# A change to a kernel

A Trainium2 kernel in raw Bass. Each change is traced through the code before it is run; then its result is given, and at the end why.

## The inputs

From the reference program:

~~~python
kernel_name = 'mk_conv_preact_d2_conv_nchw512_361ed1'
~~~

The reference program's inputs, by name, type and shape:

~~~text
x: float32 [8, 512, 32, 32]
L0_conv_Wqkv: float32 [512, 1536]
L0_conv_bqkv: float32 [1536]
L0_conv_Wout: float32 [512, 512]
L0_conv_bout: float32 [512]
L1_conv_ln_w: float32 [512]
L1_conv_ln_b: float32 [512]
L1_conv_wq: float32 [8, 64, 64]
L1_conv_wk: float32 [8, 64, 64]
L1_conv_wv: float32 [8, 64, 64]
L1_conv_w_out: float32 [512, 512]
L1_conv_b_out: float32 [512]
L1_conv_off_dw_w: float32 [64, 1, 6, 6]
L1_conv_off_dw_b: float32 [64]
L1_conv_off_pw_w: float32 [2, 64]
L1_conv_cpb_w1: float32 [128, 2]
L1_conv_cpb_b1: float32 [128]
L1_conv_cpb_w2: float32 [128, 128]
L1_conv_cpb_b2: float32 [128]
L1_conv_cpb_w3: float32 [1, 128]
L1_conv_cpb_b3: float32 [1]
~~~

## The kernel

This version passes the check below. Parts that the changes do not touch are left out, as marked.

~~~python
from contextlib import ExitStack
import concourse.bass as bass
from concourse import mybir
ALU = mybir.AluOpType
ACT = mybir.ActivationFunctionType
F32 = mybir.dt.float32
F32R = mybir.dt.float32r
BF16 = mybir.dt.bfloat16
AX = mybir.AxisListType
P = 128
B, C, HW = 8, 512, 1024
CT = C // P
# ... lines 13 to 19 left out
PXT = HW // P
# ... lines 21 to 62 left out
def build(nc, x, wqkv, bqk, bv, wo0, bo0, lnw, lnb, lnwt, lnbt, wqT, wkT, wvT, woT, bo1, dww, dwb, pwT,
          w1T, b1, w2T, b2, w3c, b3, c_ident, c_gavg, c_gxy, c_grid, out):
    with ExitStack() as ctx:
# ... lines 66 to 92 left out
        GAVG = sb("group_average", [P, P])
# ... lines 94 to 96 left out
        AT_QK = SBUF_END - 32768
# ... lines 98 to 107 left out
        X = at("x_image", [P, CT, HW], AT_QK)
# ... lines 109 to 134 left out
        OT_ALL = OT[:].rearrange("p t q -> p (t q)")
# ... lines 136 to 138 left out
        E = OT_ALL[0:64, 2048:3584].bitcast(BF16).rearrange("p (b c) -> p b c", b=6)
# ... lines 140 to 147 left out
        GST = sb("channel_stats", [P, CT, 2])
        GSS = sb("group_stats", [P, CT, 2])
# ... lines 150 to 161 left out
        RB = sb("recips_b", [P, 2, 256])
        T4 = sb("conv_sums", [P, 256])
        TG = sb("conv_gelu", [P, CT, 64])
        OFF = sb("offsets", [64, 16])
        VXY = sb("vgrid", [64, 16])
        IXY = sb("sample_xy", [64, 16])
        WT = sb("pixel_weights_T", [P, PXT, CT, 32])
        KV = sb("sampled", [P, CT, 64])
        KZR = sb("k_blocks", [P, CT * WIN * 8 + 16])
        KZ = KZR[:, 0:CT * WIN * 8].rearrange("p (t u e) -> p t u e", t=CT, u=WIN)
        VZ = sb("v_blocks", [P, CT, P])
        FP = sb("log_parts", [64, 3, P], BF16)
        FR = sb("log_rest", [64, P])
        SM = sb("sim", [P, PXT * CT, 8])
        SMX = sb("sim_max", [P, 64])
        SMS = sb("sim_sum", [P, 64])
        PS = ctx.enter_context(nc.psum_tensor("banks", [P, 8, 512], F32))
        BIG = PS[:, 0:4].rearrange("p (r s) n -> p r (s n)", r=2)
        TB = PS[:, 4:6]
# ... lines 181 to 186 stand in the diff
        rc_dram = nc.dram_tensor("recips_dram", [2, 4, P], F32).ap()
        wqk_dram = nc.dram_tensor("wqk_split", [PAIRS, 2, P, 2, CT, P], F32).ap()
        wv_dram = nc.dram_tensor("wv_split", [P, 2, CT, C], F32).ap()
        x2_dram = nc.dram_tensor("x2_dram", [B, P, CT, HW], F32).ap()
        zeroed = sem("zeroed")
        w_in = sem("w_in")
        w1_out = sem("w1_out")
        w1_in = sem("w1_in")
        w1_split = sem("w1_split")
        w_ready = sem("w_ready")
        full = [sem("ring_full0"), sem("ring_full1")]
        free = [sem("ring_free0"), sem("ring_free1")]
        x_in = sem("x_in")
        gn_in = sem("gn_in")
        gn_sum = sem("gn_sum")
        gn_var = sem("gn_var")
        gn_rstd = sem("gn_rstd")
        xn = sem("xn")
        xh_done = sem("xh_done")
# ... lines 206 to 252 left out
        kz_done = sem("kz_done")
# ... lines 254 to 261 left out
        e_done = sem("e_done")
# ... lines 263 to 280 left out
        dve_step = sem("dve_step")
# ... lines 282 to 295 left out
        def wait_after(eng, s, count):
            if count > 0:
                eng.wait_ge(s, count)
# ... lines 299 to 309 left out
        def rows_landed(eng, count):
            for part in range(2):
                eng.wait_ge(rows_in[part], 192 * count)
        def h2_bank(c):
            return (TB[:, 0], TB[:, 1], MB)[c % 3]
        block = ctx.enter_context(nc.Block())
        @block.sync
        def _(sp):
            loads = [(W[:, :, 2 * C:3 * C], wqkv.rearrange("(t p) n -> p t n", p=P)[:, :, 2 * C:3 * C]),
# ... lines 319 to 323 left out
                     (IDENT[:], c_ident), (GAVG[:], c_gavg), (GXY[:], c_gxy), (GRID[:], c_grid)]
# ... lines 325 to 327 left out
            sp.dma_start(X[:], x[0].rearrange("(t p) n -> p t n", p=P)).then_inc(x_in, 16)
            for dst, src in loads:
                sp.dma_start(dst, src).then_inc(w_in, 16)
            sp.wait_ge(zeroed, 1)
            padded = [(W3Z[:, 31:32], w3c)]
            for h in range(2):
                rows = slice(64 * h, 64 * h + 64)
                padded.append((PWZ[rows, 2 * h:2 * h + 2], pwT))
                for dst, src in ((WQB, wqT), (WKB, wkT), (WVB, wvT)):
                    padded.append((dst[rows, :, rows], src.rearrange("(t h) i o -> h i t o", h=2)[h]))
            for dst, src in padded:
                sp.dma_start(dst, src).then_inc(w_in, 16)
# ... lines 340 to 354 left out
            for w, src in enumerate((WQS, WKS)):
                sp.dma_start(wqk_dram[:, w].rearrange("c p h t m -> p c (h t m)"),
                             src[:].rearrange("p c h t m -> p c (h t m)").bitcast(F32)).then_inc(split_out, 16)
# ... lines 358 to 361 left out
                    sp.wait_ge(piece_full, (i - 1) * MAXES + (10 if c == 0 else 12))
                elif c in (2, 3):
                    wait_full(sp, ("q" if c == 2 else "k", 0, i))
                elif c >= 4:
                    sp.wait_ge(piece_full, i * MAXES + (c - 4) * 2 + 2)
                sp.dma_start(WQ[:, g % 2].bitcast(F32), wqk_dram[c // 2, c % 2]).then_inc(wq_in[g % 2], 16)
            load_wq(0, 0)
            load_wq(1, 0)
            load_wq(2, 0)
            load_wq(3, 0)
            def recips_around(u, i):
                b, k = u % 2, u // 2
                sp.wait_ge(rc_done, i * OUTS + u + 1)
                sp.dma_start(rc_dram[b].rearrange("m q -> q m"), RC[:, b], allow_slow_non_contiguous=True)\
                    .then_inc(rc_out[b], 16)
                sp.wait_ge(rc_out[b], i * 128 + 16 * k + 16)
                wait_after(sp, ot_done, i * OUTS + u - 1)
                for h in range(2):
                    sp.dma_start(RB[D * h:D * h + D, b],
# ... lines 381 to 387 stand in the diff
                    sp.dma_start(rows_dram[0:6, s].rearrange("b (o n) -> o b n", n=C), E[s:64:PTS]).then_inc(rows_out, 16)
            def load_rows(j):
                sp.wait_ge(rows_out, (j + 1) * 16 * PTS)
                for part, cols in enumerate((slice(0, FIRST_ROWS), slice(FIRST_ROWS, WIN * C))):
                    for s in range(4):
                        for d in range(3):
                            sp.dma_start(RR[32 * s + ROWS * d:32 * s + ROWS * d + ROWS, cols], rows_dram[:, s, cols])\
                                .then_inc(rows_in[part], 16)
            def load_residual(j):
                sp.wait_ge(x2_out, 64 * (j + 1))
                for t in range(CT):
                    sp.dma_start(XR[:, t], x2_dram[j, :, t]).then_inc(xr_in[t], 16)
            def load_wo1(j):
                sp.wait_ge(l3_done, j * WIN + WIN)
                sp.dma_start(WO1, woT.rearrange("(t p) n -> p t n", p=P)).then_inc(wo1_in, 16)
            def store(j):
                yj = out[j].rearrange("(t p) n -> p t n", p=P)
                for t in range(CT):
                    if t < 2:
                        wait_emptied(sp, ("o1", t, j))
                    else:
                        sp.wait_ge(o1c_done if t == 2 else o1d_done, j + 1)
                    sp.dma_start(yj[:, t], XR[:, t]).then_inc(y_out, 16)
# ... lines 411 to 417 stand in the diff
                    if i + 1 < B:
                        if u in (9, 11):
                            load_wq(u // 2 - 4, i + 1)
                        if u == 10:
                            wait_full(sp, ("s", 47, i))
                            sp.dma_start(X[:], x[i + 1].rearrange("(t p) n -> p t n", p=P)).then_inc(x_in, 16)
                        if u == 12 and i:
                            sp.wait_ge(kvt_full, 2 * i)
                            sp.dma_start(WV[:].bitcast(F32), wv_dram).then_inc(wv_in, 16)
                sp.wait_ge(av_full, i * OUTS + OUTS)
                sp.dma_start(WO0, wo0.rearrange("(t p) n -> p t n", p=P)).then_inc(wo0_in, 16)
                for t in range(CT):
                    sp.dma_start(XR[:, t], x[i].rearrange("(t p) n -> p t n", p=P)[:, t]).then_inc(xr_in[t], 16)
                for t in range(CT):
                    wait_emptied(sp, ("o0", t, i))
                    if t == CT - 1 and i:
                        load_rows(i - 1)
                    sp.dma_start(x2_dram[i, :, t], X2[:, t]).then_inc(x2_out, 16)
                if i:
# ... lines 437 to 451 left out
        def _(pool):
            n_steps = [0]
            def link(ins):
                n_steps[0] += 1
                ins.then_inc(pool_step, 1)
                pool.wait_ge(pool_step, n_steps[0])
            def rstd(dst, src, n, ready, done, k):
                pool.wait_ge(ready, k)
                pool.tensor_tensor(dst, src, NEGHALF[:, 0:n], ALU.pow).then_inc(done, 1)
            link(pool.memset(NEGHALF[:], -0.5))
            rstd(GRS[:], GVE[:], CT, gn_var, gn_rstd, 1)
            for i in range(B):
                if i + 1 < B:
                    rstd(GRS[:], GVE[:], CT, gn_var, gn_rstd, 2 * i + 2)
                rstd(GRS[:], GVE[:], CT, gn_var, gn_rstd, min(2 * i + 3, 2 * B))
# ... lines 467 to 473 left out
                for r in range(PXT):
                    ins = pool.tensor_tensor(XP[:, r], XP[:, r], LNW[:], ALU.mult)
                link(ins)
                for r in range(PXT):
                    ins = pool.tensor_tensor(XP[:, r], XP[:, r], LNB[:], ALU.add)
# ... lines 479 to 482 left out
        def _(pe):
            def project(name, weights, n0, moving, dst=None):
                if dst is None:
                    wait_free(pe, name)
                    dst = slot(name)
                for n in range(2):
                    for k in range(CT):
                        mm = pe.matmul(dst[:, 512 * n:512 * n + 512], weights[:, k, n0:n0 + P],
# ... lines 491 to 494 left out
            def project_halves(dst, w, c, ks):
                for k in ks:
                    for a, half in ((0, XH), (0, XL), (1, XH)):
                        mm = pe.matmul(dst, WQ[:, w, a, k], half[:, k, c:c + 512], start=(k == 0 and a == 0 and half is XH),
# ... lines 499 to 538 left out
            def value_product(u, half, i):
                p = u // 4
                if half == 0:
                    pe.wait_ge(t_free[0], i * STEPS + 2 * u + 2)
                    pe.wait_ge(t_free[1], i * STEPS + 2 * u + 2)
                    wait_after(pe, ot_done, i * OUTS + u)
                    if u == 0 and i:
                        pe.wait_ge(off_done, i)
                for kt in range(4 * half, 4 * half + 4):
                    for h in range(2):
                        hc = (2 * p + h) * D
                        mm = pe.matmul(OB[D * h:D * h + D, 0:256], V[:, kt, hc:hc + D], PT[:, u % 2, h, kt],
                                       start=(kt == 0), stop=(kt == KT - 1))
                if half == 1:
                    mm.then_inc(av_full, 1)
            def piece(n, i):
                p, which, half = piece_of(n)
                w, c = which // 2, 512 * (which % 2)
                if half == 0:
                    pe.wait_ge(wq_in[w], 16 * (PAIRS * i + p + 1))
                    wait_after(pe, piece_free, (i * 3 + p - 1) * PIECES + which)
                    if n == 0 and i >= 2:
                        pe.wait_ge(o1c_done, i - 1)
# ... lines 562 to 572 stand in the diff
                    if i >= 2:
                        pe.wait_ge(wv_in, 16 * (i - 1))
                wait_free(pe, ("v", n, i))
                for s in range(2):
                    tt = 2 * n + s
                    for k in range(CT):
                        for half, a in ((XH, 0), (XH, 1), (XL, 0)):
                            mm = pe.matmul(slot(("v", n, i))[:, 512 * s:512 * s + 512], half[:, k, P * tt:P * tt + P],
                                           WV[:, a, k], start=(k == 0 and half is XH and a == 0),
                                           stop=(k == CT - 1 and half is XL))
                filled(mm, ("v", n, i))
            def offsets(j):
                pe.wait_ge(gelu_done, j + 1)
                if j >= 1:
                    pe.wait_ge(o1c_done, j)
                for t in range(CT):
                    mm = pe.matmul(OB[0:64, 4 * t:4 * t + 4], TG[:, t], PWZ[:], start=(t == 0), stop=True,
                                   skip_group_check=True)
                mm.then_inc(off_full, 1)
            def turn_weights(j):
# ... lines 593 to 595 left out
                for t in range(CT):
                    mm = pe.transpose(MB[:, P * t:P * t + P], PW[:, P * t:P * t + P], IDENT[:])
                mm.then_inc(pw_turned, 1)
            def sample(f, j):
                pe.wait_ge(wt_done, j + 1)
                pe.wait_ge(xp_affine, j + 1)
                wait_after(pe, kv_done, 2 * j + f)
                for r in range(4):
                    for t in range(CT):
                        mm = pe.matmul(MB[32 * t:32 * t + 32, P * r:P * r + P], WT[:, 4 * f + r, t],
                                       XP[:, 4 * f + r, P * t:P * t + P], start=(r == 0), stop=True,
                                       skip_group_check=True)
                mm.then_inc(kvt_full, 1)
            def turn_rows():
                for r in range(4):
                    mm = pe.transpose(MB[:, P * r:P * r + P], PW[:, P * r:P * r + P], IDENT[:])
                return mm
            def turn_sampled(f, j):
                pe.wait_ge(kvt_done, 2 * j + f + 1)
                turn_rows().then_inc(kv_full, 1)
            def sampled_keys(j):
                pe.wait_ge(kv_done, 2 * j + 2)
                for t in range(CT):
                    mm = pe.matmul(MB[:, 64 * t:64 * t + 64], WKB[:, t], KV[:, t],
                                   start=(t == 0), stop=True, skip_group_check=True)
                mm.then_inc(kp_full, 1)
# ... lines 622 to 629 stand in the diff
                        mm = pe.matmul(MB[32 * t:32 * t + 32, P * r:P * r + P], KZR[:, c0:c0 + 32],
                                       A[:, t, P * (4 * f + r):P * (4 * f + r) + P], start=(r == 0), stop=True,
                                       skip_group_check=True)
                mm.then_inc(simt_full, 1)
            def turn_similarities(f, j):
                pe.wait_ge(simt_done, 2 * j + f + 1)
                turn_rows().then_inc(sim_full, 1)
            def sampled_values(j):
                pe.wait_ge(sim_done, 2 * j + 2)
                for t in range(CT):
                    mm = pe.matmul(MB[0:64, P * t:P * t + P], KV[:, t], WVB[:, t],
                                   start=(t == 0), stop=True, skip_group_check=True)
                mm.then_inc(vp_full, 1)
            def pixels(i):
                pe.wait_ge(gnorm_dve, i + 1)
                pe.wait_ge(gnorm_act, i + 1)
                for n in range(4):
                    wait_free(pe, ("tp", n, i))
                    for s in range(2):
                        for t in range(CT):
# ... lines 650 to 668 left out
            def mlp(j):
# ... lines 670 to 692 left out
                def mlp3(v):
                    for w in range(2):
                        pe.wait_ge(h2_done[w], j * UNITS + 2 * v + 2)
                    for s in range(4):
                        mm = pe.matmul(OB[32 * s:32 * s + 32, :], W3Z[:, 31 - v:63 - v],
                                       H2[:, (2 * v + s // 2) % 4, 512 * (s % 2):512 * (s % 2) + 512],
                                       start=(v == 0), stop=(v == WIN - 1), skip_group_check=True)
# ... lines 700 to 731 left out
            def apply_values(j):
                for t in range(CT):
                    wait_emptied(pe, ("at", t, j))
                    wait_free(pe, ("av", t, j))
                    for n in range(2):
                        mm = pe.matmul(slot(("av", t, j))[:, 512 * n:512 * n + 512], VZ[:, t],
                                       AT[:, t, 512 * n:512 * n + 512], start=True, stop=True)
                    filled(mm, ("av", t, j))
                for t in range(CT):
                    wait_emptied(pe, ("av", t, j))
                pe.wait_ge(wo1_in, 16 * (j + 1))
            def output(t, j):
                if t < 2:
                    project(("o1", t, j), WO1, P * t, OL)
                elif t == 2:
                    project(None, WO1, P * t, OL, OM_ALL).then_inc(o1c_full, 1)
                else:
                    pe.wait_ge(bs_done, j + 1)
                    project(None, WO1, P * t, OL, TB_ALL).then_inc(o1d_full, 1)
# ... lines 751 to 757 stand in the diff
                values(n, 0)
            first_pair(0, 0)
            first_pair(1, 0)
            scores(0, 0)
            for i in range(B):
                piece(0, i)
                for n in range(STEPS):
                    if n + 1 < STEPS:
                        scores(n + 1, i)
                    turn(n, 0, i)
                    if n >= 2:
                        value_product(n // 2 - 1, n % 2, i)
                    if i + 1 < B and n == STEPS - 1:
                        values(0, i + 1)
                    if i and n == 25:
# ... lines 773 to 781 stand in the diff
                        turn_similarities(1, i - 1)
                    turn(n, 1, i)
                    if piece_of(n + 1) and (n + 1) % KT != KT - 1:
                        piece(n + 1, i)
                    if piece_of(n + 2) and (n + 2) % KT == KT - 1:
                        piece(n + 2, i)
                    if i and n == 1:
                        offsets(i - 1)
                    if i and n == 23:
                        turn_weights(i - 1)
                    if i and n == 24:
                        sample(0, i - 1)
                    if i and n == 25:
# ... lines 795 to 800 stand in the diff
                        similarities(1, i - 1)
                    if i and n == 30:
                        sampled_values(i - 1)
                for half in range(2):
                    value_product(OUTS - 1, half, i)
                if i + 1 < B:
                    values(1, i + 1)
                pe.wait_ge(ot_done, i * OUTS + OUTS)
                pe.wait_ge(wo0_in, 16 * (i + 1))
                for t in range(CT):
# ... lines 811 to 817 stand in the diff
                if i:
                    mlp(i - 1)
                else:
                    first_pair(0, 1)
                    first_pair(1, 1)
                channels(i)
                if i:
                    turn_bias(i - 1)
                queries(i)
                if i:
                    if i + 1 < B:
                        first_pair(0, i + 1)
                    attend(i - 1)
                    if i + 1 < B:
                        first_pair(1, i + 1)
                    apply_values(i - 1)
                    for t in range(3):
                        output(t, i - 1)
                if i + 1 < B:
# ... lines 837 to 857 left out
        def _(act):
            def high(name, part, first, i, done):
                wait_full(act, (name, 0, i))
                act.activation(QK[:, 0, part], slot((name, 0, i)), ACT.Identity,
                               bias=BQK[:, first:first + 1]).then_inc(done, 1)
            def high_piece(n, i):
# ... lines 864 to 866 left out
                act.activation(QK[:, p % 2, 2 * (which // 2), c:c + 512], MB, ACT.Identity,
# ... lines 868 to 890 left out
            def tanh(j):
                act.wait_ge(off_full, j + 1)
                act.activation(OFF[:], OB[0:64, 0:16], ACT.Tanh).then_inc(off_done, 1)
            def keep_sampled(f, j):
                act.wait_ge(kvt_full, 2 * j + f + 1)
                act.activation(PW[:], MB, ACT.Copy).then_inc(kvt_done, 1)
            def keep_similarities(f, j):
                act.wait_ge(simt_full, 2 * j + f + 1)
                act.activation(PW[:], MB, ACT.Copy).then_inc(simt_done, 1)
# ... lines 900 to 929 left out
            def bias_rows(j):
                act.wait_ge(l3_done, j * WIN + WIN)
                act.activation(BSR, OB, ACT.Identity, bias=B3[:, 0:1]).then_inc(bsr_done, 1)
# ... lines 933 to 949 left out
            def x_high(t, i):
                act.wait_ge(xn, i * CT + t + 1)
                act.activation(XH[:, t], X[:, t], ACT.Copy).then_inc(xh_done, 1)
# ... lines 953 to 959 left out
            for t in range(CT):
                for w, dst in enumerate((WQS, WKS)):
                    act.activation(dst[:, :, 0, t], W[:, t, C * w:C * w + C].rearrange("p (c m) -> p c m", m=P),
# ... lines 963 to 1038 left out
        def _(dve):
# ... lines 1040 to 1044 left out
            def link(ins):
                n_steps[0] += 1
                ins.then_inc(dve_step, 1)
                dve.wait_ge(dve_step, n_steps[0])
# ... lines 1049 to 1054 left out
            link(dve.tensor_copy(WB1P[:, 0], WB1[:]))
            link(dve.tensor_tensor(WB1R[:], WB1[:], WB1P[:, 0], ALU.subtract))
            link(dve.tensor_copy(WB1P[:, 1], WB1R[:]))
            link(dve.tensor_tensor(WB1[:], WB1R[:], WB1P[:, 1], ALU.subtract))
            dve.tensor_copy(WB1P[:, 2], WB1[:]).then_inc(w1_split, 1)
            link(dve.tensor_copy(W2H[:], W2[:]))
            dve.tensor_tensor(W2L[:], W2[:], W2H[:].bitcast(F32), ALU.subtract).then_inc(w_ready, 1)
            def split_values():
                for t in range(2):
                    dve.wait_ge(v_split_hi, t + 1)
                    dve.tensor_tensor(WV[:, 1, 2 * t:2 * t + 2], W[:, 2 * t:2 * t + 2, 2 * C:3 * C],
                                      WV[:, 0, 2 * t:2 * t + 2].bitcast(F32), ALU.subtract).then_inc(v_split, 1)
            def split_keys():
                for t in range(CT):
                    for w, dst in enumerate((WQS, WKS)):
                        dve.wait_ge(qk_split_hi, 2 * t + w + 1)
                        dve.tensor_tensor(dst[:, :, 1, t], W[:, t, C * w:C * w + C].rearrange("p (c m) -> p c m", m=P),
                                          dst[:, :, 0, t].bitcast(F32), ALU.subtract).then_inc(qk_split, 1)
            def group_parts(src, t):
                for s in range(2):
                    ins = dve.bn_stats(BNS[:, t, s], src[:, t, 512 * s:512 * s + 512])
                return ins
            def group_channels(last):
                link(last)
                dve.memset(PAUSE[:], 0.0)
                for t in range(CT):
                    ins = dve.bn_aggr(GST[:, t], BNS[:, t].rearrange("p s e -> p (s e)"))
# ... lines 1082 to 1090 stand in the diff
            def normalise(t):
                dve.tensor_scalar(X[:, t], X[:, t], GSS[:, t, 0:1], GRS[:, t:t + 1], ALU.subtract, ALU.mult)\
                    .then_inc(xn, 1)
            def x_low(t, i):
                dve.wait_ge(xh_done, i * CT + t + 1)
                dve.tensor_tensor(XL[:, t], X[:, t], XH[:, t].bitcast(F32), ALU.subtract).then_inc(xl_done, 1)
            def add_value_bias(n, i):
                wait_full(dve, ("v", n, i))
                if n == 0 and i:
                    dve.wait_ge(av_full, i * OUTS)
                freed(dve.tensor_tensor(V[:, 2 * n:2 * n + 2], slot(("v", n, i)).rearrange("p (s c) -> p s c", s=2),
                                        VB[:].unsqueeze(1).broadcast_to([P, 2, C]), ALU.add), ("v", n, i))
            def low(name, part, first_b, i, hi):
                dve.wait_ge(hi, i + 1)
                wait_full(dve, (name, 0, i))
                freed(dve.scalar_tensor_tensor(out=QK[:, 0, part + 1], in0=slot((name, 0, i)),
                                               scalar=BQK[:, first_b:first_b + 1],
                                               in1=QK[:, 0, part].bitcast(F32),
                                               op0=ALU.add, op1=ALU.subtract), (name, 0, i))
            def low_piece(n, i):
                p, which, _ = piece_of(n)
                c, first_b, part = 512 * (which % 2), 4 * (which // 2), 2 * (which // 2)
                dve.wait_ge(piece_hi, (i * 3 + p - 1) * PIECES + which + 1)
                dve.scalar_tensor_tensor(out=QK[:, p % 2, part + 1, c:c + 512], in0=MB,
                                         scalar=BQK[:, first_b + p:first_b + p + 1],
                                         in1=QK[:, p % 2, part, c:c + 512].bitcast(F32),
                                         op0=ALU.add, op1=ALU.subtract).then_inc(piece_free, 1)
            def row_max(m, i):
                wait_full(dve, ("s", m, i))
                dve.tensor_reduce(NM[:, m:m + 1], slot(("s", m, i)), AX.X, ALU.max, negate=True).then_inc(mx, 1)
# ... lines 1121 to 1135 left out
            def outputs(u, i):
# ... lines 1137 to 1140 left out
                dve.tensor_tensor(OT[:, u // 4, 256 * (u % 4):256 * (u % 4) + 256], OB[:, 0:256], RB[:, u % 2],
                                  ALU.mult).then_inc(ot_done, 1)
            def residual(t, i):
                wait_full(dve, ("o0", t, i))
                dve.wait_ge(xr_in[t], x_loads(i))
                ins = dve.scalar_tensor_tensor(out=X2[:, t], in0=slot(("o0", t, i)), scalar=BO0[:, t:t + 1],
# ... lines 1147 to 1149 left out
            def window(t, i):
                for a in range(4):
                    ins = dve.tensor_scalar(windowed(A[:, t])[:, a], raster(X2[:, t])[:, a], GSS[:, t, 0:1],
# ... lines 1153 to 1158 left out
            def row_means(after):
                dve.wait_ge(dve_step, after)
# ... lines 1161 to 1163 left out
                link(ins)
# ... lines 1165 to 1173 left out
            def convolve(n, i):
# ... lines 1175 to 1178 left out
                link(dve.tensor_tensor(prod, q, w.unsqueeze(1).broadcast_to([P, 64, 5, 5]), ALU.mult))
                ins = dve.tensor_reduce(T4[:].rearrange("p (u o) -> p u o", o=4)[:, :, n],
                                        PROD.rearrange("p (u e) -> p u e", e=25), AX.X, ALU.add)
                if n == 3:
                    ins.then_inc(conv_done, 1)
                else:
                    link(ins)
            grid = GRID[:].rearrange("p (a b) -> p a b", a=2)
            def sample_points(j):
                dve.wait_ge(off_done, j + 1)
                link(dve.scalar_tensor_tensor(out=VXY[:], in0=OFF[:], scalar=4.0, in1=GXY[:], op0=ALU.mult, op1=ALU.add))
                link(dve.tensor_scalar(VXY[:], VXY[:], 2.0, 1.0, ALU.mult, ALU.subtract))
                link(dve.tensor_scalar(IXY[:], VXY[:], 1.0, 8.0, ALU.add, ALU.mult))
                link(dve.tensor_scalar(IXY[:], IXY[:], 1.0, 0.5, ALU.subtract, ALU.mult))
            def log_inputs(j):
                pos = LNI[:, 0].rearrange("p (a b) -> p a b", b=8)
                link(dve.tensor_tensor(pos, grid[:, 1:2].broadcast_to([64, 16, 8]),
                                       VXY[:].unsqueeze(2).broadcast_to([64, 16, 8]), ALU.subtract))
                link(dve.tensor_scalar(LNI[:, 1], LNI[:, 0], -1.0, 0.0, ALU.mult, ALU.max))
                dve.tensor_scalar(LNI[:, 0], LNI[:, 0], 0.0, None, ALU.max).then_inc(log_in, 1)
            def hats(j):
                link(dve.tensor_tensor(HAT[:], grid[:, 0:1].broadcast_to([64, 16, 8]),
                                       IXY[:].unsqueeze(2).broadcast_to([64, 16, 8]), ALU.subtract))
                link(dve.scalar_tensor_tensor(out=HAT[:], in0=HAT[:], scalar=-1.0, in1=HAT[:], op0=ALU.mult, op1=ALU.max))
                link(dve.tensor_scalar(HAT[:], HAT[:], -1.0, 1.0, ALU.mult, ALU.add))
                link(dve.tensor_scalar(HAT[:], HAT[:], 0.0, None, ALU.max))
                hat = HAT[:].rearrange("p (g o) e -> p g o e", o=2)
                dve.tensor_tensor(PW[0:64].rearrange("p (g y x) -> p g y x", y=8, x=8),
                                  hat[:, :, 1].unsqueeze(3).broadcast_to([64, 8, 8, 8]),
                                  hat[:, :, 0].unsqueeze(2).broadcast_to([64, 8, 8, 8]), ALU.mult).then_inc(pw_done, 1)
            def log_split(j):
                dve.wait_ge(log_out, j + 1)
                link(dve.tensor_tensor(FR[:], LNO[:, 0], LNO[:, 1], ALU.subtract))
                link(dve.tensor_copy(FP[:, 0], FR[:]))
                link(dve.tensor_tensor(FR[:], FR[:], FP[:, 0], ALU.subtract))
# ... lines 1214 to 1226 stand in the diff
                    src = MB[64 * g:64 * g + 64].rearrange("p (t z b u e) -> p z b t u e", t=CT, z=2, b=PXT, u=2)[:, 0]
                    for w in range(2):
                        c0 = 8 * w + 4 * g
                        ins = dve.tensor_copy(WT[64 * w:64 * w + 64, :, :, c0:c0 + 4], src[:, :, :, w])
                ins.then_inc(wt_done, 1)
            def sampled(f, j):
                dve.wait_ge(kv_full, 2 * j + f + 1)
                for g in range(2):
                    src = MB[64 * g:64 * g + 64].rearrange("p (b t z u h e) -> p z t b u h e", b=4, t=CT, z=2, u=2, h=2)[:, 0]
                    dst = KV[64 * g:64 * g + 64].rearrange("p t (b u e) -> p t b u e", b=PXT, u=2)[:, :, 4 * f:4 * f + 4]
                    for w in range(2):
                        ins = dve.tensor_copy(dst[:, :, :, w], src[:, :, :, w, g])
                ins.then_inc(kv_done, 1)
            def key_blocks(j):
                dve.wait_ge(kp_full, j + 1)
                for g in range(2):
                    rows = slice(64 * g, 64 * g + 64)
                    ins = dve.tensor_scalar(KZ[rows, :, :, 4 * g:4 * g + 4],
                                            MB[rows, 0:256].rearrange("p (t u e) -> p t u e", t=CT, u=WIN),
                                            D ** -0.5, None, ALU.mult)
                ins.then_inc(kz_done, 1)
            def value_blocks(j):
                dve.wait_ge(vp_full, j + 1)
                for g in range(2):
                    rows = slice(64 * g, 64 * g + 64)
                    ins = dve.tensor_copy(VZ[rows, :, rows], MB[0:64].rearrange("p (t c) -> p t c", t=CT)[:, :, rows])
                ins.then_inc(vz_done, 1)
            def sim_rows(f, j):
                dve.wait_ge(sim_full, 2 * j + f + 1)
                for w in range(2):
                    rows = slice(64 * w, 64 * w + 64)
                    ins = dve.tensor_copy(SM[rows, 16 * f:16 * f + 16],
                                          MB[rows].rearrange("p (n z u e) -> p n z u e", z=2, u=2, e=8)[:, :, 0, w])
                ins.then_inc(sim_done, 1)
            def mlp(j, i):
# ... lines 1262 to 1269 left out
                for u in range(UNITS):
# ... lines 1271 to 1278 left out
                    if i is not None:
                        if u < PXT:
                            ins = row_stats(u, i)
                            if u == PXT - 1:
                                after = mark(ins)
                        if u == PXT + 1:
                            row_means(after)
                        if u == PXT + 4:
                            row_shifts(i)
            def bias_softmax(j):
                dve.wait_ge(bt_full, j + 1)
                for g in range(2):
                    src = TB[64 * g:64 * g + 64, 0].rearrange("p (t j u) -> p u t j", j=4, u=32)
                    for w in range(2):
                        ins = dve.tensor_copy(BS[64 * w:64 * w + 64, :, :, 4 * g:4 * g + 4], src[:, w:WIN:2])
# ... lines 1294 to 1296 left out
                link(dve.tensor_tensor(SM[:], SM[:], BS.rearrange("p b t e -> p (b t) e"), ALU.add))
                link(dve.tensor_reduce(SMX[:], sm, AX.X, ALU.max))
                dve.tensor_tensor(sm, sm, SMX[:].unsqueeze(2).broadcast_to([P, 64, 4]), ALU.subtract).then_inc(sm_in, 1)
                dve.wait_ge(sm_exp, j + 1)
                link(dve.tensor_reduce(SMS[:], sm, AX.X, ALU.add))
                link(dve.reciprocal(SMS[:], SMS[:]))
                dve.wait_ge(az_zero, j + 1)
                for w in range(2):
                    rows = slice(64 * w, 64 * w + 64)
                    dve.tensor_tensor(az_window(w), SM[rows].rearrange("p (b t) (g j) -> p b (t g) j", b=PXT, g=2),
                                      SMS[rows].rearrange("p (b g) -> p b g", b=PXT).unsqueeze(3)
                                      .broadcast_to([64, PXT, 8, 4]), ALU.mult).then_inc(az_done, 1)
# ... lines 1309 to 1313 left out
                    freed(ins, ("at", t, j))
            def apply_values(j):
                for t in (1, 3):
                    wait_full(dve, ("av", t, j))
                    freed(dve.tensor_copy(OL[:, t], slot(("av", t, j))), ("av", t, j))
            def result(t, j):
                src = slot(("o1", t, j)) if t < 2 else (OM_ALL if t == 2 else TB_ALL)
                if t < 2:
                    wait_full(dve, ("o1", t, j))
                else:
                    dve.wait_ge(o1c_full if t == 2 else o1d_full, j + 1)
                dve.wait_ge(xr_in[t], x2_loads(j))
                ins = dve.scalar_tensor_tensor(out=XR[:, t], in0=src, scalar=BO1[:, t:t + 1], in1=XR[:, t],
                                               op0=ALU.add, op1=ALU.add)
                if t < 2:
                    freed(ins, ("o1", t, j))
                else:
                    ins.then_inc(o1c_done if t == 2 else o1d_done, 1)
            dve.wait_ge(x_in, 16)
# ... lines 1333 to 1339 stand in the diff
            split_values()
            for t in range(CT):
                x_low(t, 0)
            split_keys()
            for n in range(4):
                add_value_bias(n, 0)
            low("q", 0, 0, 0, q_hi)
            low("k", 2, 4, 0, k_hi)
            for h in range(2):
                row_max(h, 0)
            for i in range(B):
                for n in range(STEPS):
                    if n + 1 < STEPS:
                        for h in range(2):
                            row_max(2 * n + 2 + h, i)
                    if i and n == 24:
                        weights_turned(i - 1)
                    if i and n == 25:
                        sampled(0, i - 1)
                    if i and n == 26:
                        sampled(1, i - 1)
                    if i and n == 27:
                        key_blocks(i - 1)
                    if i and n == 28:
                        sim_rows(0, i - 1)
                    if i and n == 29:
                        sim_rows(1, i - 1)
                    if i and n == 31:
                        value_blocks(i - 1)
                    if i + 1 < B:
# ... lines 1370 to 1387 stand in the diff
                            x_low(2, i + 1)
                            x_low(3, i + 1)
                    if n % 2:
                        recips(n // 2, i)
                        if n >= 3:
# ... lines 1393 to 1399 stand in the diff
                        low_piece(n + 2, i)
                    if i and n == 2:
                        sample_points(i - 1)
                    if i and n == 3:
                        log_inputs(i - 1)
                    if i and n == 4:
# ... lines 1406 to 1413 stand in the diff
                outputs(OUTS - 1, i)
                for t in range(CT):
# ... lines 1416 to 1422 stand in the diff
                dve.scalar_tensor_tensor(out=GNB[:], in0=GSS[:, :, 0], scalar=-1.0, in1=GRS[:], op0=ALU.mult,
                                         op1=ALU.mult).then_inc(gn2_ready, 1)
                window(0, i)
                window(2, i).then_inc(gnorm_dve, 1)
                if i + 1 < B:
                    add_value_bias(3, i + 1)
                if i:
                    mlp(i - 1, i)
                else:
                    for r in range(PXT):
                        ins = row_stats(r, i)
                    row_means(mark(ins))
                    row_shifts(i)
                    low("q", 0, 0, 1, q_hi)
                    low("k", 2, 4, 1, k_hi)
                for t in (1, 3):
                    affine(t, i)
                if i:
                    bias_softmax(i - 1)
                    if i + 1 < B:
                        low("q", 0, 0, i + 1, q_hi)
                    attend(i - 1)
                    if i + 1 < B:
                        low("k", 2, 4, i + 1, k_hi)
                    apply_values(i - 1)
                for t in range(CT):
                    wait_emptied(dve, ("lq", t, i))
                for n in range(4):
                    if i and n in (1, 2):
                        result(n - 1, i - 1)
                    convolve(n, i)
                if i:
                    result(2, i - 1)
                if i + 1 < B:
                    for h in range(2):
                        row_max(h, i + 1)
                if i:
                    result(3, i - 1)
            sample_points(B - 1)
# ... lines 1462 to 1468 stand in the diff
            key_blocks(B - 1)
            sim_rows(0, B - 1)
            sim_rows(1, B - 1)
            value_blocks(B - 1)
            mlp(B - 1, None)
            bias_softmax(B - 1)
            attend(B - 1)
            apply_values(B - 1)
            for t in range(CT):
                result(t, B - 1)
N_LOADS = 23 + 9
def windowed(ap):
    return ap.rearrange("p (a b y x) -> p a y b x", a=4, b=4, y=8)
def raster(ap):
    return ap.rearrange("p (a y b x) -> p a y b x", a=4, y=8, b=4)
def kernel(**inputs):
    import numpy as np
    import concourse.bacc as bacc
    from concourse.bass_utils import run_bass_kernel_spmd
# ... lines 1488 to 1490 left out
    part = np.arange(P)
    group = (part[:, None] // 16 == part[None, :] // 16).astype(np.float32) / 16
# ... lines 1493 to 1496 left out
    grid = np.ascontiguousarray(np.broadcast_to(grid, (64, 16)))
# ... lines 1498 to 1534 left out
~~~

## The check

Each version is built for the chip and then run in the instruction-level simulator with its race detector on. The run must end, and the outputs must be finite and agree with the reference within bounds. A version can fail by a data race, a semaphore race, a deadlock, NaN or inf, wrong values, a read of memory that it has not written, or a refusal by the build. The simulator fills memory that was never written with NaN and refuses most reads of bytes that still belong to an earlier tile. The race detector takes semaphore waits and drains, with what follows from them, as order. Queue order serves between TensorE's matmuls and transposes, except in the row-tile case below; on another engine it does not order a compute instruction's write after an earlier compute instruction's read, whatever the distance. It also counts as data races, when nothing orders them, two engines on one PSUM bank and 32-partition quadrant, reads included; two matmuls from different row tiles of one tiling mode into one bank and quadrant; and two Pool instructions in which different Q7 cores both read or both write the same 16 partitions, the cores being counted from each operand's start partition. A wait on an engine's compute instruction covers its earlier compute instructions. Most reads of SBUF or PSUM bytes last written under another tensor's name are refused, padding included.

## Change 1, to the kernel above

~~~diff
--- before.py
+++ after.py
@@ -181,6 +181,8 @@
         TB_ALL = TB.rearrange("p s n -> p (s n)")
         OB = PS[:, 6]
         MB = PS[:, 7]
+        GSO = OB[:, 256:264]
+        GSM = MB[:, 0:8]
         OM_ALL = PS[:, 6:8].rearrange("p s n -> p (s n)")
         rows_dram = nc.dram_tensor("mlp_rows", [ROWS, PTS, WIN * C], BF16).ap()
         w1_dram = nc.dram_tensor("mlp_w1_dram", [3, ROWS, P], BF16).ap()
@@ -381,7 +383,7 @@
                                  rc_dram[b, 2 * h:2 * h + 2].rearrange("m q -> (m q)").partition_broadcast(D))\
                         .then_inc(rb_in[b], 16)
             def rows_to_dram(j):
-                sp.wait_ge(e_done, j + 1)
+                sp.wait_ge(e_done, 6 * (j + 1))
                 if j:
                     rows_landed(sp, j)
                 for s in range(PTS):
@@ -411,7 +413,7 @@
             for i in range(B):
                 for u in range(OUTS):
                     recips_around(u, i)
-                    if u == 4 and i:
+                    if u == 6 and i:
                         rows_to_dram(i - 1)
                     if u in (1, 3, 5, 7):
                         load_wq(4 + u // 2, i)
@@ -562,11 +564,11 @@
                 mm = project_halves(MB, w, c, (2 * half, 2 * half + 1))
                 if half == 1:
                     mm.then_inc(piece_full, 1)
-            def group_sums(k, after=0):
+            def group_sums(k, dst, after=0):
                 pe.wait_ge(gn_in, k)
                 wait_after(pe, vz_done, after)
-                pe.matmul(MB[:, 0:8], GAVG[:], GST[:].rearrange("p t s -> p (t s)"), start=True, stop=True)\
-                    .then_inc(gn_sum, 1)
+                pe.matmul(dst, GAVG[:], GST[:].rearrange("p t s -> p (t s)"), start=True, stop=True,
+                          skip_group_check=True).then_inc(gn_sum, 1)
             def values(n, i):
                 if n == 0:
                     pe.wait_ge(xl_done, i * CT + CT)
@@ -622,8 +624,6 @@
             def similarities(f, j):
                 pe.wait_ge(kz_done, j + 1)
                 wait_after(pe, sim_done, 2 * j + f)
-                if f == 0 and j + 2 < B:
-                    pe.wait_ge(gn_var, 2 * j + 4)
                 for r in range(4):
                     for t in range(CT):
                         c0 = (t * WIN + 2 * (4 * f + r)) * 8
@@ -751,7 +751,7 @@
             pe.wait_ge(w_in, 16 * N_LOADS)
             pe.wait_ge(w_ready, 1)
             pe.wait_ge(w1_in, 64)
-            group_sums(1)
+            group_sums(1, GSM)
             pe.wait_ge(v_split_hi, 2)
             pe.wait_ge(v_split, 2)
             for n in range(4):
@@ -773,9 +773,6 @@
                         turn_sampled(0, i - 1)
                     if i and n == 26:
                         turn_sampled(1, i - 1)
-                    if i + 1 < B and n == 27:
-                        wait_after(pe, kz_done, i)
-                        group_sums(2 * i + 2)
                     if i and n == 28:
                         turn_similarities(0, i - 1)
                     if i and n == 29:
@@ -795,6 +792,8 @@
                         sample(1, i - 1)
                     if i and n == 26:
                         sampled_keys(i - 1)
+                    if i + 1 < B and n == 26:
+                        group_sums(2 * i + 2, GSO)
                     if i and n == 27:
                         similarities(0, i - 1)
                     if i and n == 28:
@@ -811,7 +810,7 @@
                     project(("o0", t, i), WO0, P * t, OT)
                 if i + 1 < B:
                     values(2, i + 1)
-                group_sums(min(2 * i + 3, 2 * B), i)
+                group_sums(min(2 * i + 3, 2 * B), GSM, i)
                 if i + 1 < B:
                     values(3, i + 1)
                 pixels(i)
@@ -1082,9 +1081,9 @@
                 link(ins)
                 link(dve.tensor_tensor(SQ[:], GST[:, :, 0], GST[:, :, 0], ALU.mult))
                 dve.tensor_tensor(GST[:, :, 1], GST[:, :, 1], SQ[:], ALU.add).then_inc(gn_in, 1)
-            def group_variance(k):
+            def group_variance(k, src):
                 dve.wait_ge(gn_sum, k)
-                link(dve.tensor_copy(GSS[:].rearrange("p t s -> p (t s)"), MB[:, 0:8]))
+                link(dve.tensor_copy(GSS[:].rearrange("p t s -> p (t s)"), src))
                 link(dve.tensor_tensor(SQ[:], GSS[:, :, 0], GSS[:, :, 0], ALU.mult))
                 link(dve.tensor_tensor(GVE[:], GSS[:, :, 1], SQ[:], ALU.subtract))
                 dve.tensor_scalar(GVE[:], GVE[:], 0.0, GN_EPS, ALU.max, ALU.add).then_inc(gn_var, 1)
@@ -1214,13 +1213,10 @@
                 link(dve.tensor_copy(FP[:, 1], FR[:]))
                 link(dve.tensor_tensor(FR[:], FR[:], FP[:, 1], ALU.subtract))
                 link(dve.tensor_copy(FP[:, 2], FR[:]))
-            def log_rows(j):
-                for part in range(3):
-                    f = FP[:, part].rearrange("p (g o e) -> p g o e", o=2, e=8)
-                    for o in range(2):
-                        src = f[:, :, o].unsqueeze(2 if o == 0 else 3).broadcast_to([64, 8, 8, 8])
-                        ins = dve.tensor_copy(E[:, 2 * part + o].rearrange("p (g y x) -> p g y x", y=8, x=8), src)
-                ins.then_inc(e_done, 1)
+            def log_row(part, o, j):
+                f = FP[:, part].rearrange("p (g o e) -> p g o e", o=2, e=8)
+                src = f[:, :, o].unsqueeze(2 if o == 0 else 3).broadcast_to([64, 8, 8, 8])
+                dve.tensor_copy(E[:, 2 * part + o].rearrange("p (g y x) -> p g y x", y=8, x=8), src).then_inc(e_done, 1)
             def weights_turned(j):
                 dve.wait_ge(pw_turned, j + 1)
                 for g in range(2):
@@ -1333,7 +1329,7 @@
             for t in range(CT):
                 ins = group_parts(X, t)
             group_channels(ins)
-            group_variance(1)
+            group_variance(1, GSM)
             dve.wait_ge(gn_rstd, 1)
             for t in range(CT):
                 normalise(t)
@@ -1370,18 +1366,17 @@
                         if n == 24:
                             dve.wait_ge(x_in, 16 * (i + 2))
                             group_parts(X, 0)
+                            group_parts(X, 1)
                         if n == 25:
-                            group_parts(X, 1)
                             group_parts(X, 2)
                         if n == 26:
                             group_channels(group_parts(X, 3))
+                        if n == 27:
+                            group_variance(2 * i + 2, GSO)
                         if n == 28:
-                            dve.wait_ge(gn_rstd, 2 * i + 2)
-                            normalise(0)
-                            normalise(1)
-                        if n == 29:
                             normalise(2)
                             normalise(3)
+                        if n == 29:
                             x_low(0, i + 1)
                             x_low(1, i + 1)
                         if n == 30:
@@ -1393,7 +1388,9 @@
                             outputs(n // 2 - 1, i)
                     copy_turned(n, i)
                     if i + 1 < B and n == 27:
-                        group_variance(2 * i + 2)
+                        dve.wait_ge(gn_rstd, 2 * i + 2)
+                        normalise(0)
+                        normalise(1)
                     if piece_of(n + 1) and n % KT in (0, 2, 4):
                         low_piece(n + 1, i)
                     if piece_of(n + 2) and n % KT == 5:
@@ -1406,8 +1403,8 @@
                         hats(i - 1)
                     if i and n == 5:
                         log_split(i - 1)
-                    if i and n == 6:
-                        log_rows(i - 1)
+                    if i and 6 <= n < 12:
+                        log_row((n - 6) // 2, (n - 6) % 2, i - 1)
                 if i + 1 < B:
                     add_value_bias(0, i + 1)
                     add_value_bias(1, i + 1)
@@ -1416,7 +1413,7 @@
                     residual(t, i)
                     ins = group_parts(X2, t)
                 group_channels(ins)
-                group_variance(min(2 * i + 3, 2 * B))
+                group_variance(min(2 * i + 3, 2 * B), GSM)
                 if i + 1 < B:
                     add_value_bias(2, i + 1)
                 dve.wait_ge(gn_rstd, min(2 * i + 3, 2 * B))
@@ -1462,7 +1459,9 @@
             log_inputs(B - 1)
             hats(B - 1)
             log_split(B - 1)
-            log_rows(B - 1)
+            for part in range(3):
+                for o in range(2):
+                    log_row(part, o, B - 1)
             weights_turned(B - 1)
             sampled(0, B - 1)
             sampled(1, B - 1)
~~~

### Trace

1. The diff, hunk by hunk.
 - New views: `GSO = OB[:, 256:264]` (PSUM bank 6, columns 256 to 263) and `GSM = MB[:, 0:8]` (bank 7).
 - `rows_to_dram`: the `e_done` count becomes `6 * (j + 1)`.
 - The SP call to it moves from `u == 4` to `u == 6`.
 - `group_sums` takes `dst` and sets `skip_group_check=True`.
 - `similarities` loses its wait on `gn_var`, count 2j+4.
 - The first call becomes `group_sums(1, GSM)`.
 - The PE call at n = 27, with its `kz_done` wait, is removed.
 - `group_sums(2 * i + 2, GSO)` is added at the tail of n = 26.
 - The call after the output projection uses GSM.
 - `group_variance` takes `src`.
 - `log_rows` becomes `log_row`, one `e_done` increment per row.
 - The first DVE call uses GSM.
 - The DVE schedule of `group_parts`, `group_variance` and `normalise` over n = 24 to 29 is shifted.
 - `log_row` runs at n = 6 to 11.
 - The final variance uses GSM, and the tail loops over six `log_row` calls.

2. Do the `e_done` counts agree? For i = 1, n = 6..11 gives (part, o) = (0,0), (0,1), (1,0), (1,1), (2,0), (2,1), six increments, and SP waits for 6. At i = 7, j = 6, the total is 42 = 6 * 7. The tail adds six, making 48 = 6 * 8. The counts match.

3. Does splitting the rows expose FP? `log_split` ends with `link(dve.tensor_copy(FP[:, 2], FR[:]))`, whose wait covers earlier DVE instructions, so every `log_row` reads completed FP. FP is not rewritten until the next image.

4. Can `outputs` overwrite E before SP has read it? E occupies OT columns 2048 to 3583, which are u = 8 to 13. `outputs(8)` is issued at n = 19. SP reaches u = 6 after `rc_done` for u = 6, produced at DVE n = 13, and the rows are complete at n = 11, so no cycle arises there. The wait inside `outputs` is among the lines left out (1137 to 1140), and nothing is claimed from it.

5. Does the shifted statistics order hold? At n = 24 `group_parts(X, 0)` and `(X, 1)` follow the `x_in` wait, part 2 follows at n = 25 and part 3 at n = 26. `group_channels` links before `bn_aggr`. At n = 27 `group_variance` precedes the wait `gn_rstd >= 2 * i + 2` and normalise 0 and 1. Normalise 2 and 3 at n = 28 come after that wait on the same queue. `x_low(0)` at n = 29 waits on `xh_done`, which needs `xn`. These dependencies are covered.

6. Is removing the `gn_var` wait in `similarities` harmless for bank 7? The mid-image sums no longer touch MB, so the matmul at n = 27 has no statistics read of MB to wait for. The protection for the new bank 6 read must therefore come from elsewhere.

7. What else uses bank 6 at that time? `value_product(n // 2 - 1, n % 2, i)` writes `OB[D * h:D * h + D, 0:256]`. At n = 26 it is u = 12, half 0, kt 0..3. It waits on `ot_done` for i * OUTS + 12, so `outputs(11)` has finished reading OB. At n = 27 it is u = 12, half 1, kt 4..7, with `start=(kt == 0)` false. The new `group_sums` lands exactly between these halves, since its call stands at the tail of n = 26.

8. What does its `start=True` do to the open sum? The Trainium skill's page "PSUM — Partial Sum Buffer" states that the first matmul of a group clears the written bits over the whole 2 KiB bank in every quadrant it writes. `GAVG` has 128 columns, so all four quadrants of bank 6 are cleared, and only columns 256 to 263 are set again. At n = 27 kt = 4 finds clear bits on columns 0 to 255 and overwrites the sum of kt 0..3. Output u = 12 loses half its keys. Disjoint columns do not protect it. This occurs for i = 0 to 6.

9. Is the DVE read of GSO ordered against the next PE writes in that bank? DVE at n = 27 runs `row_max(56, i)` and `row_max(57, i)`, then for i ≥ 1 `key_blocks`, then `group_variance(2 * i + 2, GSO)`. This waits on `gn_sum`, which orders it after `group_sums`. The other side is PE at n = 27: `scores(28, i)`, `turn(27, 0, i)`, `value_product(12, 1, i)`. For half 1 the printed body contains no wait: the `t_free` and `ot_done` waits stand under `if half == 0`. PE does not wait on `gn_var` anywhere here.

10. Could `scores(28)` or `turn(27, 0)` imply that wait? The row maxima for step 27 are issued at DVE n = 26, and `copy_turned(26)` is also issued at n = 26, both before `group_variance`. `copy_turned(27)` comes after `group_variance`, and a wait on it before `turn(27, 0)` would be circular. The bodies of `scores` and `turn` are left out; a slot wait there can reach only earlier row maxima or exponentials. DVE's own `row_max(56)` first needs `scores(28)` to be full, so PE is already moving on to `turn(27, 0)` and half 1 while DVE has yet to read GSO.

11. Does the column difference rescue that pair? The read covers bank 6 on partitions 0 to 127, and the matmuls write partitions 0 to 63 and 64 to 127 of bank 6. The same skill page says that a TensorE write and a VectorE read on one bank and quadrant collide even at disjoint columns, and that the guard must be by bank and quadrant. The check counts this as a data race. It is already present at i = 0, since the call requires only `i + 1 < B`.

12. Are the remaining bank 7 uses sound? `group_sums(2 * i + 3, GSM, i)` keeps its `vz_done` wait, and the DVE read follows through `gn_sum`. The final k is capped at 2 * B = 16, giving k = 1, 2, 3, ..., 16 consistently on both engines. Nothing further fails there.

13. Forecast: two faults follow from using bank 6. The cleared written bits would give finite wrong values, seen only when outputs are compared. The unordered DVE read of GSO against the u = 12 half 1 matmuls is met during the first image, where the race detector should stop the run. The data race ranks first, with wrong values behind it.

Verdict before the run: it fails with a data race (chance of passing: 3 in 100).

### Result

The version failed with a data race.

~~~text
PsumBankConflict: PSUM bank conflict (core 0): DVE READ(banks) and the earlier PE WRITE(banks) both use PSUM bank 6, partitions 0-31, and nothing orders them: the earlier instruction is PE instruction #1283 and engine DVE is only synchronized with PE instructions through #1270.
Prior Instruction I-3294 :  PE Matmult out=[dt.float32@banks_set+3072:[[4096, 64], [1, 256]]] in=[dt.float32@exps_turned_56_set+1536:[[8192, 128], [1, 256]], dt.float32@values_54_set+3456:[[4096, 128], [1, 64]]] start_tensor_calc=False stop_tensor_calc=False tile_size=(128, 64) tile_position=(0, 0) 
Current Instruction I-27065 : DVE TensorCopy wait:S[gn_sum]>=2 out=[dt.float32@group_stats_set:[[8, 128], [1, 8]]] in=[dt.float32@banks_set+3328:[[4096, 128], [1, 8]]]  update:S[dve_step]++1
Prior Instruction Traceback:
  File 
~~~

## Trying a fix

Steps 8 and 9 found it: PE #1283, kt 6 of `value_product(12, 1, i)`, and DVE's `GSO` read share bank 6 unordered. A repair needs the sums after half 1, with the read before half 0 of u = 13; the wait on `outputs(12)` supplies the latter.

~~~diff
--- before.py
+++ after.py
@@ -774,4 +774,6 @@
                     if i and n == 26:
                         turn_sampled(1, i - 1)
+                    if i + 1 < B and n == 27:
+                        group_sums(2 * i + 2, GSO)
                     if i and n == 28:
                         turn_similarities(0, i - 1)
@@ -793,6 +795,4 @@
                     if i and n == 26:
                         sampled_keys(i - 1)
-                    if i + 1 < B and n == 26:
-                        group_sums(2 * i + 2, GSO)
                     if i and n == 27:
                         similarities(0, i - 1)
~~~

`gn_sum` now follows half 1, so the DVE read is ordered behind it; `outputs(12)` comes later on DVE, and half 0 of u = 13 waits for it. Clearing bits then meets a finished sum, whose data stays readable. DVE waits for `turn(27, 1, i)` before `copy_turned(27, i)`: a deadlock would need a left-out wait on that copy, which is unlikely. The earlier `normalise` calls could still expose a hidden overlap. Chance of passing: 84 in 100.

The patched version passed the check.

The run confirms the order that the patch supplies on bank 6, and shows that neither the cleared bits after half 1 nor the earlier `normalise` calls fail the check; it was not run on a chip. The forecast's "unlikely" was a guess at left-out lines; the run ended without a deadlock. This cures the fault with no added wait. It gives up issuing the sums at the tail of n = 26.

## Why change 1 failed

The deciding rule, stated by the PSUM page of the Trainium skill and applied by the check, is order per bank and quadrant. Before the change the sums stood in bank 7, for i ≥ 1 between the wait on `kz_done` and the wait on `gn_var` in `similarities`; at i = 0, the image of the message, neither wait applied. The change took them to bank 6, between the two halves of u = 12, where the matmuls of half 1 do not wait for the read of `GSO` and the read does not wait for them.

The fault is real on a chip: the page reports errors and wrong read data if the two accesses overlap in time.

The trace in hindsight. The trace's forecast was right. Step 9 decided it, with step 11 supplying the bank rule. Step 10 rests partly on the bodies of `scores` and `turn`, which are left out; the message settles that they order nothing for this pair. Step 4 leaves the wait in `outputs` open, and the patched version, which keeps the E schedule, shows no fault there. Step 8 tells a second fault, not the reported one, although the try credits it with step 9. That fault is absent from the patched version: the sums come after kt = 7, and u = 13 begins with its own `start=(kt == 0)`. Its wrong values were never seen in a run.

To carry over. When a small matmul is moved into a PSUM bank that holds a longer accumulation, check that its `start=True` does not clear the bits of a sum still open in that bank and its quadrants, and that every other PE write to that bank and those quadrants is ordered before or after the read of the small result, whatever the columns.
